# A change to a kernel

A Trainium2 kernel in raw Bass. Each change is traced through the code before it is run; then its result is given, and at the end why.

## The inputs

From the reference program:

~~~python
kernel_name = 'mk_sandwich_d2_jaxref_r8_966fe1'
~~~

The reference program's inputs, by name, type and shape:

~~~text
L0_attn_hidden_states: float32 [2, 512, 512]
L0_attn_W_in: float32 [2048, 512]
L0_attn_conv_w: float32 [1024, 4]
L0_attn_conv_b: float32 [1024]
L0_attn_W_x: float32 [64, 1024]
L0_attn_W_dt: float32 [1024, 32]
L0_attn_b_dt: float32 [1024]
L0_attn_A_log: float32 [1024, 16]
L0_attn_D: float32 [1024]
L0_attn_W_out: float32 [512, 1024]
L0_ffn_gate_qweight: int32 [64, 1376]
L0_ffn_gate_scales: float16 [4, 1376]
L0_ffn_gate_zeros: int32 [4, 172]
L0_ffn_up_qweight: int32 [64, 1376]
L0_ffn_up_scales: float16 [4, 1376]
L0_ffn_up_zeros: int32 [4, 172]
L0_ffn_down_qweight: int32 [172, 512]
L0_ffn_down_scales: float16 [11, 512]
L0_ffn_down_zeros: int32 [11, 64]
L1_attn_Wq: float32 [512, 16, 32]
L1_attn_bq: float32 [16, 32]
L1_attn_Wk: float32 [512, 16, 1]
L1_attn_bk: float32 [16, 1]
L1_attn_Wv: float32 [512, 16, 1]
L1_attn_bv: float32 [16, 1]
L1_ffn_gate_w: float32 [512, 8]
L1_ffn_up_w: float32 [512, 1024]
L1_ffn_down_w: float32 [1024, 512]
L1_ffn_fc1_w: float32 [512, 256]
L1_ffn_fc2_w: float32 [256, 512]
L1_ffn_expert_w: float32 [256, 256]
L1_ffn_ln_gamma: float32 [512]
L1_ffn_ln_beta: float32 [512]
~~~

## The kernel

This version passes the check below. Parts that the changes do not touch are left out, as marked.

~~~python
import numpy as np
import concourse.bass as bass
from concourse import mybir
from contextlib import ExitStack
F32 = mybir.dt.float32
F16 = mybir.dt.float16
F32R = mybir.dt.float32r
I32 = mybir.dt.int32
ALU = mybir.AluOpType
ACT = mybir.ActivationFunctionType
AX = mybir.AxisListType
P = 128
NB = 2
L = 512
NT = L // P
H = 512
KH = H // P
DIN = 1024
DC = DIN // P
NS = 16
R = 32
KCONV = 4
INTER = 1376
IC = -(-INTER // P)
IPAD = IC * P
DH = 16
NH = 32
# ... lines 28 to 30 left out
NE = 8
HCS = 4
DBS = 3
SG = 4
GN = NS // SG
QP = GN * KH // 2
NCH = NB * DC
NPAIR = NCH * QP
BIG = 1e30
TINY = 1e-20
# ... lines 41 to 44 left out
POOL_C = (1, 4, 6)
def on_pool(i):
    return i % QP in POOL_C
def dve_c(i):
# ... lines 49 to 61 stand in the diff
    if cc + 2 < NCH and s == (1 if cc == DT_LATE else 0):
        items += [("dt", cc + 2)]
    return items + SIDE.get((cc, s), [])
def pair_of(item):
    for cc in range(NCH):
        for s in range(GN):
            if item in side_work(cc, s):
                return cc * QP + 2 * s
# ... lines 70 to 76 stand in the diff
    items += [("tr", "ffn", 0, t) for t in range(NT)]
    items += [("out", 1, t) for t in range(NT)]
    for i in range(IC):
        items += [("g", 0, i), ("u", 0, i)]
        if i == IC - 1:
            items += [("tr", "ffn", 1, t) for t in range(NT)]
# ... lines 83 to 90 left out
    for b in range(NB):
# ... lines 92 to 94 left out
        for i in range(MI):
            items += [("up", b, i)]
            if b == 0 and i == 1:
                items += [("tr", "att", 1, t) for t in range(NT)]
            if b == 0 and i == 2:
                items += [("qkv", 1)]
            if b == 0 and i == MI - 1:
# ... lines 102 to 112 stand in the diff
          down_in, fc1_in, fc2_in, exp_in, gamma_in, beta_in, out):
    WORK = pe_order()
    LN = ln_order()
    NG = len(LN)
    XN = {}
    for item in WORK:
# ... lines 119 to 124 left out
    with ExitStack() as ctx:
        def sem(name):
            return ctx.enter_context(nc.semaphore(name))
# ... lines 128 to 130 left out
        def at(name, kb, shape, dt=F32):
            return nc.alloc_sbuf_tensor_at(name, [P, *shape], dt, offset=base + int(kb * KB))
        x = at("x", 0, [NB * NT, H])
        ident = at("ident", 16, [P])
        meanmat = at("meanmat", 16.5, [64])
        shift = at("shift", 16.75, [1], I32)
        epst = at("epst", 16.78125, [2])
        bst = at("bst", 16.8125, [NT, 6])
        mv = at("mv", 17, [NG, NT, 2])
        std = at("std", 18, [NG, NT])
        rstd = at("rstd", 18.5, [NG, NT])
# ... lines 142 to 147 left out
        mask = at("mask", 26.875, [SG])
        wx = at("wx", 20, [DC, 64])
        wdt = at("wdt", 22, [DIN])
        par = at("par", 26, [3, DC])
        convw = at("convw", 26.125, [DC, KCONV])
        aneg = at("aneg", 26.25, [KH, DC, GN])
        w_x = at("w_x", 27, [KH, DIN])
        w_g = at("w_g", 43, [KH, DIN])
# ... lines 156 to 158 left out
        rep_dt = at("rep_dt", 91, [2, KH, L])
        rep_du = at("rep_du", 107, [2, KH, L])
        u0 = at("u0", 123, [DC, L])
        u1 = at("u1", 139, [DC, L])
        u = [u0, u1]
        g = at("g", 155, [DC, L])
        gated = [g, u0]
        dbu = at("dbu", 171, [DBS, 2, L])
# ... lines 167 to 172 stand in the diff
        sq = at("sq", 201, [L])
        rr = at("rr", 201, [L])
        ssmn = at("ssmn", 203, [L])
        dt_t = at("dt_t", 205, [L])
        obuf = [at("obuf0", 195, [NT, H]), at("obuf1", 141, [NT, H])]
        zr = at("zr", 59, [IPAD // 8], I32)
        zi = at("zi", 60, [IPAD], I32)
        zs = at("zs", 66, [IPAD], F16)
        zo = at("zo", 69, [IPAD])
        zdr = at("zdr", 75, [H // 8], I32)
        zdi = at("zdi", 76, [H], I32)
        zds = at("zds", 78, [H], F16)
        zdo = at("zdo", 79, [H])
        shifts = at("shifts", 81, [8], I32)
# ... lines 187 to 236 left out
        lat_hi = at("lat_hi", 195, [LAT, L], F32R)
        lat_lo = at("lat_lo", 199, [LAT, L], F32R)
        eo_hi = at("eo_hi", 97, [LAT, L], F32R)
        eo_lo = at("eo_lo", 101, [LAT, L], F32R)
# ... lines 241 to 250 stand in the diff
        ld_b = [[sem(f"ld_b{b}_{n}") for n in range(GN)] for b in range(NB)]
        ld_c = [[sem(f"ld_c{b}_{n}") for n in range(GN)] for b in range(NB)]
        ld_rdt = [sem(f"ld_rdt{n}") for n in range(2)]
        ld_rdu = [sem(f"ld_rdu{n}") for n in range(2)]
        rep_stored = sem("rep_stored")
# ... lines 256 to 262 left out
        a_ready = sem("a_ready")
        work_ready = sem("work_ready")
# ... lines 265 to 269 left out
        conv_ready = sem("conv_ready")
        u_ready = sem("u_ready")
        sq_ready = sem("sq_ready")
        sq_taken = sem("sq_taken")
# ... lines 274 to 280 stand in the diff
        gate_copied = [sem(f"gate_copied{b}") for b in range(NB)]
        eps_ready = sem("eps_ready")
        exp_done = sem("exp_done")
        bmul_done = sem("bmul_done")
# ... lines 285 to 326 left out
        def bank(item):
            return psum[:, RING + ring(item)[0], :]
        def taken_sem(item):
            return taken[ring(item)[0]]
        def wait_work(eng, item):
            eng.wait_ge(work_ready, WORK[item] + 1)
        def wait_taken(eng, item):
            eng.wait_ge(taken_sem(item), ring(item)[1] + 1)
# ... lines 335 to 339 left out
        @block.sync
        def _(sp_):
            def load(dst, src, s):
                sp_.dma_start(dst, src).then_inc(s, 16)
# ... lines 344 to 372 stand in the diff
            sp_.wait_ge(z_stored, 32)
            def store_bc(b):
                sp_.wait_ge(ssmn_ready, b + 1)
                sp_.dma_start(bc_dram[b], ssmn[R:R + 2 * NS, :]).then_inc(bc_stored, 16)
                sp_.wait_ge(bc_stored, 16 * (b + 1))
            def load_b(b, n):
                if b:
                    sp_.wait_ge(bmul_done, (DC - 1) * QP + 2 * n + 2)
                load(bc[:, n, :], bc_dram[b:b + 1, SG * n:SG * (n + 1), :].broadcast_to([P // SG, SG, L]), ld_b[b][n])
            def load_c(b, n):
                if b:
                    wait_c(sp_, (DC - 1) * QP + 2 * n + 1)
# ... lines 385 to 395 stand in the diff
                for k in range(KH):
                    load(rep_dt[:, cc % 2, k, :], spread(rep_dram[0, cc], k), ld_rdt[cc % 2])
                if cc >= 2:
                    sp_.wait_ge(bmul_done, (cc - 1) * QP)
# ... lines 400 to 410 stand in the diff
                store_rep(cc)
                load_rep(cc)
                if cc == DC - 2:
                    wait_taken(sp_, ("x", 1, DC - 1))
# ... lines 415 to 441 left out
            wait_taken(sp_, ("out", 0, NT - 1))
# ... lines 443 to 488 left out
        def _(pe):
            def start(item):
                used = ring(item)[1]
                if used:
                    pe.wait_ge(taken_sem(item), used)
            def turn(layer, b, t, src):
# ... lines 495 to 498 left out
                for k in range(KH):
                    last = pe.transpose(bank(item)[:, k * P:(k + 1) * P], src[:, n, k * P:(k + 1) * P], ident[:])
                last.then_inc(work_ready, 1)
            def product(item, parts, rows=P, cols=slice(0, L)):
                for n, (lhsT, rhs) in enumerate(parts):
                    last = pe.matmul(bank(item)[0:rows, cols], lhsT, rhs, start=(n == 0), stop=(n == len(parts) - 1))
# ... lines 505 to 512 left out
            def ssm_first(c):
                pe.wait_ge(u_ready, c + 1)
                last = pe.matmul(psum[0:2 * R, 0, :], wx[:, c, :], u0[:, c, :], start=(c == 0), stop=(c == DC - 1))
                if c == DC - 1:
                    last.then_inc(ssm_ready, 1)
            def ssm_second():
# ... lines 519 to 521 left out
                product(item, [(wx[:, c, :], u1[:, c, :]) for c in range(DC)], rows=2 * R).then_inc(work_ready, 1)
            def ms_part(b):
                item = ("ms", b)
                start(item)
                pe.wait_ge(sq_ready, b + 1)
                product(item, [(meanmat[0:2 * R, :], sq[0:2 * R, :])], rows=2 * R).then_inc(work_ready, 1)
            def dt_part(cc):
# ... lines 529 to 532 left out
                product(item, [(wdt[0:2 * R + 1, c * P:(c + 1) * P], ssmn[0:2 * R + 1, :])]).then_inc(work_ready, 1)
            def gate_part(b, c):
                item = ("gate", b, c)
                start(item)
                product(item, [(w_g[:, k, c * P:(c + 1) * P], xT[:, k, :]) for k in range(KH)])\
                    .then_inc(work_ready, 1)
            def out_part(b, t):
                item = ("out", b, t)
                start(item)
                product(item, [(gated[b][:, c, t * P:(t + 1) * P], wout[:, c, :]) for c in range(DC)])\
                    .then_inc(work_ready, 1)
            def qkv_part(b):
                pe.wait_ge(ld_att, 16 * 7)
                pe.wait_ge(wq_done, 2)
                for t in range(NT):
                    wait_taken(pe, ("tr", "att", b, t))
                start(("qkv", b))
                for t in range(NT):
# ... lines 551 to 578 stand in the diff
            for cc in range(NCH):
                b, c = divmod(cc, DC)
                for s in range(GN):
                    for item in side_work(cc, s):
# ... lines 583 to 586 left out
                        if item[0] == "x":
                            if item[2] == 0:
                                for t in range(NT):
                                    wait_taken(pe, ("tr", "ssm", 1, t))
# ... lines 591 to 601 left out
                    if s == 0:
# ... lines 603 to 605 left out
                        for k in range(KH):
                            last = pe.matmul(y_rows(k), diag[:, k * P // KH:(k + 1) * P // KH], u[b][:, c, :],
                                             start=True, stop=False)
                        last.then_inc(diag_used, 1)
                    i = cc * QP + 2 * s
                    if cc == 0 and s == 0:
                        pe.wait_ge(stk_ready, 1)
                    wait_c(pe, i + 1)
                    for k in range(KH):
                        last = pe.matmul(y_rows(k), stk[:], hc[:, (i + k // 2) % HCS, k % 2, :], start=False,
# ... lines 616 to 622 left out
            for b in range(NB):
                for t in range(NT):
                    wait_taken(pe, ("tr", "ffn", b, t))
                def down(i):
# ... lines 627 to 633 left out
                    for t in range(NT):
                        cols = slice(t * P, (t + 1) * P)
                        for n, (v, w) in enumerate(halves(it_hi[:, k % 2, cols], it_lo[:, k % 2, cols],
                                                          d_hi[:, i, :], d_lo[:, i, :])):
                            last = pe.matmul(psum[:, t, :], v, w, start=(i == 0 and n == 0),
# ... lines 639 to 674 left out
            for b in range(NB):
# ... lines 676 to 718 left out
                def moe_down(i):
# ... lines 720 to 727 left out
                    for t in range(NT):
                        tok = slice(t * P, (t + 1) * P)
                        for n, (v, w) in enumerate(halves(h2_hi[:, k % 2, tok], h2_lo[:, k % 2, tok],
                                                          moe_w["down"][1][:, i, :], moe_w["down"][2][:, i, :])):
                            last = pe.matmul(psum[:, t, :], v, w, start=(i == 0 and n == 0),
# ... lines 733 to 757 left out
        def _(dve):
            n_chain = [0]
            def link(ins):
                n_chain[0] += 1
                ins.then_inc(dve_chain, 1)
                dve.wait_ge(dve_chain, n_chain[0])
            def stats(group, tiles):
                n = LN[group]
                for j, tile in enumerate(tiles):
                    last = dve.bn_stats(bst[:, j, :], tile)
                link(last)
                for j in range(len(tiles)):
                    last = dve.bn_aggr(mv[:, n, j, :], bst[:, j, :])
                last.then_inc(stats_ready, 1)
                dve.wait_ge(stats_ready, n + 1)
            def inv_std(group, tiles):
                n = LN[group]
                dve.wait_ge(std_ready, n + 1)
# ... lines 776 to 779 left out
            def x_tiles(b):
                return [x[:, b * NT + t, :] for t in range(NT)]
# ... lines 782 to 788 left out
            def conv(b, c):
                item = ("x", b, c)
                dve.wait_ge(conv_ready, b * DC + c + 1)
                a, src = u[b][:, c, :], bank(item)
                for j in range(1, KCONV):
                    last = dve.scalar_tensor_tensor(a[:, j:], src[:, 0:L - j],
# ... lines 795 to 798 left out
                last.then_inc(taken_sem(item), 1)
# ... lines 800 to 812 left out
            def times_c(i):
# ... lines 814 to 816 left out
                if i % (DC * QP) < QP:
                    dve.wait_ge(ld_c[i // (DC * QP)][n], 16)
                free_hc(i)
                dve.tensor_tensor(hc[:, i % HCS], psum[:, two, :],
                                  bc[:, GN + n, :].unsqueeze(1).broadcast_to([P, 2, L]), ALU.mult)\
                    .then_inc(cmul_done, 1)
            def dt_sum(cc):
                item = ("dt", cc)
# ... lines 825 to 832 stand in the diff
                dve.wait_ge(gate_done, b * 2 + c // 4 + 1)
                dve.tensor_tensor(gated[b][:, c, :], gated[b][:, c, :], psum[:, Y_BANK, :], ALU.mult)\
                    .then_inc(y_taken, 1)
            def normed_ssm(b):
                dve.wait_ge(rr_ready, b + 1)
                dve.tensor_tensor(ssmn[0:64, :], ssm[0:64, :], rr[0:64, :], ALU.mult).then_inc(ssmn_ready, 1)
            def out_add(b):
                group = ("out", b)
                for t in range(NT):
                    link(dve.tensor_scalar(obuf[b][:, t, :], obuf[b][:, t, :], mean_of(group, t),
                                           rstd_of(group, t), ALU.subtract, ALU.mult))
                    dve.tensor_tensor(x[:, b * NT + t, :], x[:, b * NT + t, :], obuf[b][:, t, :], ALU.add)\
                        .then_inc(out_done, 1)
# ... lines 846 to 869 stand in the diff
                                       shifts[0:rows, :].unsqueeze(1).broadcast_to([rows, n, 8]),
                                       ALU.logical_shift_right))
# ... lines 872 to 889 stand in the diff
                if not on_pool(i):
# ... lines 891 to 902 stand in the diff
                    normed_ssm(1)
                if i == pair_of(("out", 0, NT - 1)) + 4:
                    for t in range(NT):
                        wait_taken(dve, ("out", 0, t))
                    stats(("out", 0), [obuf[0][:, t, :] for t in range(NT)])
# ... lines 908 to 911 left out
                    stats(("ffn", 0), x_tiles(0))
# ... lines 913 to 915 left out
            def unpack(i):
# ... lines 917 to 922 left out
                dve.tensor_tensor(w_gu[s][:], q_gu[s][:], s_gu[s][:], ALU.mult).then_inc(q_done, 1)
                dve.tensor_tensor(w_d[s][:], q_d[s][:], s_d[s][:], ALU.mult).then_inc(q_done, 1)
# ... lines 925 to 927 left out
            def low_turned(b):
                for t in range(NT):
# ... lines 930 to 932 left out
                    dve.tensor_tensor(xf_lo[b][:, :, cols], bank(item).rearrange("p (k t) -> p k t", k=KH),
                                      xf_hi[b][:, :, cols], ALU.subtract).then_inc(taken_sem(item), 1)
# ... lines 935 to 955 left out
            def ffn_stats16(b):
                dve.wait_ge(y16_done, NT * (b + 1))
                n = LN[("ffn16", b)]
                for t in range(NT):
                    last = dve.bn_stats(bst[:, t, :], y16[:, t, :])
                link(last)
                for t in range(NT):
                    last = dve.bn_aggr(mv[:, n, t, :], bst[:, t, :])
# ... lines 964 to 998 left out
            def att_add(b):
                group = ("atto", b)
                inv_std(group, NT)
                for t in range(NT):
                    last = dve.tensor_scalar(on[:, t, :], num[:, t, :], mean_of(group, t), rstd_of(group, t),
                                             ALU.subtract, ALU.mult)
                link(last)
                for t in range(NT):
                    x3 = x[:, b * NT + t, :].rearrange("p (d h) -> p d h", d=DH)
                    last = dve.tensor_tensor(x3, x3, on[:, t, :].unsqueeze(2).broadcast_to([P, DH, NH]), ALU.add)
# ... lines 1009 to 1036 left out
                norm_tile("ffn", 0, t, xnc)
# ... lines 1038 to 1052 left out
                    stats(("ffn", 1), x_tiles(1))
# ... lines 1054 to 1064 left out
                    norm_tile("ffn", 1, 0, xnc)
                    norm_tile("ffn", 1, 1, xnc)
            norm_tile("ffn", 1, 2, xnc)
            norm_tile("ffn", 1, 3, xnc)
# ... lines 1069 to 1169 left out
        def _(act):
            n_chain = [0]
            def link(ins):
                n_chain[0] += 1
                ins.then_inc(act_chain, 1)
                act.wait_ge(act_chain, n_chain[0])
            def root(group, tiles):
                n = LN[group]
                act.wait_ge(stats_ready, n + 1)
                link(act.activation(std[:, n, 0:tiles], mv[:, n, 0:tiles, 1], ACT.Ln, bias=epst[:, 0:1]))
                act.activation(rstd[:, n, 0:tiles], std[:, n, 0:tiles], ACT.Exp, scale=-0.5)\
                    .then_inc(std_ready, 1)
            def root16(b):
                act.wait_ge(stats_ready, LN[("ffn16", b)] + 1)
                act.activation(ve16[:, b, :, 1], ve16[:, b, :, 0], ACT.Sqrt).then_inc(std_ready, 1)
            def take_turned(layer, b, t, dst):
                item = ("tr", layer, b, t)
                wait_work(act, item)
                act.copy(dst[:, :, t * P:(t + 1) * P], bank(item).rearrange("p (k t) -> p k t", k=KH))\
                    .then_inc(taken_sem(item), 1)
            def keep_gate(b, c):
                item = ("gate", b, c)
                wait_work(act, item)
                act.copy(gated[b][:, c, :], bank(item)).then_inc(taken_sem(item), 1)
            def silu_gates(b, h):
                part = slice(4 * h, 4 * h + 4)
                for c in range(4 * h, 4 * h + 4):
                    wait_taken(act, ("gate", b, c))
                act.activation(gated[b][:, part, :], gated[b][:, part, :], ACT.Silu).then_inc(gate_done, 1)
            def silu_u(h):
                part = slice(4 * h, 4 * h + 4)
                for c in range(4 * h, 4 * h + 4):
                    wait_taken(act, ("x", 1, c))
                act.activation(u1[:, part, :], u1[:, part, :], ACT.Silu).then_inc(u_ready, 1)
            def conv_tap(b, c):
                item = ("x", b, c)
                wait_work(act, item)
                act.activation(u[b][:, c, :], bank(item), ACT.Identity, bias=par[:, 0, c:c + 1],
                               scale=convw[:, c, KCONV - 1:KCONV]).then_inc(conv_ready, 1)
            def conv_silu(c):
                wait_taken(act, ("x", 0, c))
                act.activation(u0[:, c, :], u0[:, c, :], ACT.Silu).then_inc(u_ready, 1)
# ... lines 1212 to 1226 stand in the diff
                act.activation(rr[0:64, :], bank(item)[0:64, :], ACT.Ln, bias=epst[0:64, 1:2])\
                    .then_inc(taken_sem(item), 1)
                wait_taken(act, item)
                act.activation(rr[0:64, :], rr[0:64, :], ACT.Exp, scale=-0.5).then_inc(rr_ready, 1)
# ... lines 1231 to 1238 stand in the diff
            def sp_log(cc):
                act.activation(dt_t[:], dt_t[:], ACT.Ln, bias=1.0).then_inc(sp_ready, 1)
            def d_matrix(cc):
                if cc:
# ... lines 1243 to 1248 left out
                        act.wait_ge(scan_done, i - 1)
                    else:
                        act.wait_ge(cmul_done, dve_c(i - 2))
            def decay(i):
# ... lines 1253 to 1260 stand in the diff
                                          scale=aneg[:, k, c, n:n + 1])
                last.then_inc(exp_done, 1)
            def take_out(b, t):
                item = ("out", b, t)
                wait_work(act, item)
# ... lines 1266 to 1300 stand in the diff
                    late = cc == DT_LATE
                    if q == 3 + late:
                        sp_abs(cc + 2)
                    if q == 4 + late:
                        sp_exp(cc + 2)
                    if q == 5 + late:
                        sp_log(cc + 2)
                for t in range(NT):
                    if i == pair_of(("tr", "ssm", 1, t)) + 3:
                        take_turned("ssm", 1, t, xT)
                    if i == pair_of(("out", 0, t)) + 4:
                        take_out(0, t)
                for c in range(DC):
                    if i == pair_of(("x", 1, c)) + 4:
# ... lines 1315 to 1327 stand in the diff
                if i == pair_of(("x", 1, 7)) + 6:
                    silu_u(1)
                if i == pair_of(("gate", 1, 3)) + 6:
# ... lines 1331 to 1337 stand in the diff
                    root(("out", 0), NT)
                if i == pair_of(("out", 0, NT - 1)) + 14:
                    root(("ffn", 0), NT)
            def high_weights(i):
                act.wait_ge(w_done, 2 * (i + 1))
                act.copy(gu_hi[:, i, :], w_gu[i % 3][:]).then_inc(whi_done, 1)
                act.copy(d_hi[:, i, :], w_d[i % 3][:]).then_inc(whi_done, 1)
# ... lines 1345 to 1356 left out
            def high_moe_weights(load_no, n, names):
                act.wait_ge(ld_moe[load_no], 16 * 3)
                for name in names:
                    w, w_hi, _ = moe_w[name]
                    act.copy(w_hi[:], w[:]).then_inc(mw_hi[n], 1)
            def high_moe_chunk(load_no, n, name, k):
                act.wait_ge(ld_moe[load_no], 16)
                w, w_hi, _ = moe_w[name]
                act.copy(w_hi[:, k], w[:, k]).then_inc(mw_hi[n], 1)
# ... lines 1366 to 1455 left out
            for b in range(NB):
# ... lines 1457 to 1467 left out
                for t in range(NT):
                    item = ("routed", b, t)
                    wait_work(act, item)
                    act.activation(rt[b][:, t, :], bank(item), ACT.Identity, scale=rw[:, b, t:t + 1])\
                        .then_inc(taken_sem(item), 1)
# ... lines 1473 to 1475 left out
                for i in range(MI):
# ... lines 1477 to 1492 left out
                    elif i == 1:
                        for t in range(NT):
                            root(("moeo", 0, t), 1)
            for name in ("moei", "moeo"):
                for t in range(NT):
                    root((name, 1, t), 1)
        @block.gpsimd
# ... lines 1500 to 1518 stand in the diff
                                   bc[:, n, :].unsqueeze(1).broadcast_to([P, 2, L]), ALU.mult).then_inc(bmul_done, 1)
            def times_c(i):
                n = i % QP // 2
                pool.wait_ge(scan_done, i + 1)
                if i % (DC * QP) < QP:
                    pool.wait_ge(ld_c[i // (DC * QP)][n], 16)
# ... lines 1525 to 1532 stand in the diff
                cc, q = divmod(i, QP)
                if on_pool(i):
# ... lines 1535 to 1540 stand in the diff
                s = i % 3
                pool.wait_ge(q_done, 2 * i + 2)
                pool.tensor_tensor(w_gu[s][:], w_gu[s][:], z_gu[s][:], ALU.subtract).then_inc(w_done, 1)
                pool.tensor_tensor(w_d[s][:], w_d[s][:], z_d[s][:], ALU.subtract).then_inc(w_done, 1)
# ... lines 1545 to 1551 left out
            def add_out(b, tiles):
                for t in tiles:
                    k = b * NT + t
                    pool.wait_ge(yn_done, k + 1)
                    pool.tensor_tensor(x[:, k, :], x[:, k, :], rt[b][:, t, :], ALU.add).then_inc(x_done, 1)
# ... lines 1557 to 1580 left out
def kernel(**inputs):
# ... lines 1582 to 1605 left out
    arrays = {
# ... lines 1607 to 1610 left out
        "shifts_in": np.tile(np.arange(8, dtype=np.int32) * 4, (P, 1)),
# ... lines 1612 to 1647 left out
~~~

## The check

Each version is built for the chip and then run in the instruction-level simulator with its race detector on. The run must end, and the outputs must be finite and agree with the reference within bounds. A version can fail by a data race, a semaphore race, a deadlock, NaN or inf, wrong values, a read of memory that it has not written, or a refusal by the build. The simulator fills memory that was never written with NaN and refuses most reads of bytes that still belong to an earlier tile.

## Change 1, to the kernel above

~~~diff
--- before.py
+++ after.py
@@ -49,13 +49,16 @@
     return sum(not on_pool(j) for j in range(i + 1))
 def pool_c(i):
     return sum(on_pool(j) for j in range(i + 1))
-SIDE = {(0, 1): [("tr", "ssm", 1, 0), ("tr", "ssm", 1, 1)], (0, 2): [("tr", "ssm", 1, 2), ("tr", "ssm", 1, 3)],
-        (0, 3): [("x", 1, 0)], (1, 1): [("x", 1, 1)], (1, 3): [("x", 1, 2)], (2, 1): [("x", 1, 3)],
-        (2, 3): [("x", 1, 4)], (3, 1): [("x", 1, 5)], (3, 3): [("x", 1, 6)], (4, 1): [("x", 1, 7)],
+SIDE = {(0, 1): [("gate", 0, 4)], (0, 2): [("gate", 0, 5)], (0, 3): [("gate", 0, 6)],
+        (1, 1): [("gate", 0, 7), ("tr", "ssm", 1, 0), ("tr", "ssm", 1, 1)],
+        (1, 2): [("tr", "ssm", 1, 2), ("tr", "ssm", 1, 3)], (1, 3): [("x", 1, 0)], (2, 1): [("x", 1, 1)],
+        (2, 2): [("x", 1, 2)], (2, 3): [("x", 1, 3)], (3, 1): [("x", 1, 4)], (3, 2): [("x", 1, 5)],
+        (3, 3): [("x", 1, 6)], (4, 1): [("x", 1, 7)],
         (4, 3): [("gate", 1, 0)], (5, 1): [("ssm", 1)], (5, 2): [("gate", 1, 1)], (5, 3): [("ms", 1)],
         (6, 2): [("gate", 1, 2)], (6, 3): [("gate", 1, 3)], (7, 1): [("gate", 1, 4)], (7, 2): [("gate", 1, 5)],
         (7, 3): [("gate", 1, 6)], (8, 0): [("gate", 1, 7)], (8, 1): [("out", 0, 0)], (8, 3): [("out", 0, 1)],
         (9, 1): [("out", 0, 2)], (9, 3): [("out", 0, 3)]}
+GATES_FIRST = 4
 DT_LATE = DC - 2
 def side_work(cc, s):
     items = []
@@ -70,7 +73,8 @@
     return None
 def pe_order():
     items = [("tr", "ssm", 0, t) for t in range(NT)] + [("x", 0, c) for c in range(DC)]
-    items += [("ms", 0), ("gate", 0, 0), ("dt", 0), ("dt", 1)] + [("gate", 0, c) for c in range(1, DC)]
+    items += [("gate", 0, 0), ("ms", 0), ("gate", 0, 1), ("dt", 0), ("dt", 1)]
+    items += [("gate", 0, c) for c in range(2, GATES_FIRST)]
     for cc in range(NCH):
         for s in range(GN):
             items += side_work(cc, s)
@@ -102,11 +106,12 @@
                 items += [("tr", "moe", 1, t) for t in range(NT)]
     return {item: n for n, item in enumerate(items)}
 def ln_order():
-    groups = [("ssm", 0), ("ssm", 1), ("out", 0), ("ffn", 0), ("out", 1), ("ffn", 1)]
+    groups = [("ssm", 1), ("out", 0), ("ffn", 0), ("out", 1), ("ffn", 1)]
     for b in range(NB):
         groups += [("ffn16", b), ("att", b), ("atto", b), ("moe", b)]
     for b in range(NB):
         groups += [("moei", b, t) for t in range(NT)] + [("moeo", b, t) for t in range(NT)]
+    groups += [("ssm", 0)]
     return {g: n for n, g in enumerate(groups)}
 def build(nc, x_in, ident_in, meanmat_in, shift_in, shifts_in, w_in, conv_in, par_in, alog_in, wx_in, wdt_in,
           wout_in, qgu_in, qd_in, sgu_in, zgu_in, sd_in, zd_in, wq_in, wkv_in, bq_in, bkv_in, gate_in, up_in,
@@ -167,6 +172,8 @@
         al4 = at("al4", 171, [KH, DC, NS])
         am4 = at("am4", 173, [KH, DC, NS])
         du_t = at("du_t", 183, [L])
+        sel = at("sel", 185, [P // SG, SG])
+        sel1 = at("sel1", 185.5, [P // SG])
         xT = at("xT", 187, [KH, L])
         xn = at("xn", 195, [2, H])
         ssm = at("ssm", 199, [L])
@@ -241,10 +248,12 @@
         rt = [at("rt0", 35, [NT, H]), at("rt1", 171, [NT, H])]
         psum = ctx.enter_context(nc.psum_tensor("psum", [P, 8, L], F32))
         Y_BANK, RING = 4, 5
-        ld_x = [sem(f"ld_x{b}") for b in range(NB)]
+        ld_xt = [sem(f"ld_xt{t}") for t in range(NT)]
+        ld_x1 = sem("ld_x1")
+        ld_ident = sem("ld_ident")
         ld_const = sem("ld_const")
         ld_z = sem("ld_z")
-        ld_wx = [sem(f"ld_wx{k}") for k in range(KH)]
+        ld_wx = [sem(f"ld_wx{h}") for h in range(2)]
         ld_wg = sem("ld_wg")
         ld_ssmw = sem("ld_ssmw")
         ld_wout = sem("ld_wout")
@@ -274,7 +283,14 @@
         rr_ready = sem("rr_ready")
         ssmn_ready = sem("ssmn_ready")
         sp_ready = sem("sp_ready")
-        dt_ready = sem("dt_ready")
+        first_stats = sem("first_stats")
+        first_std = sem("first_std")
+        sel_ready = sem("sel_ready")
+        du0_ready = sem("du0_ready")
+        spread_done = sem("spread_done")
+        spread_dt = sem("spread_dt")
+        spread_du = sem("spread_du")
+        reset_done = sem("reset_done")
         dut_ready = sem("dut_ready")
         bias_ready = sem("bias_ready")
         stk_ready = sem("stk_ready")
@@ -344,29 +360,34 @@
             def spread(src, k):
                 return src[k * P // KH:(k + 1) * P // KH, :].rearrange("d n -> d () n")\
                     .broadcast_to([P // SG, SG, src.shape[1]])
-            load(x[:, 0:NT, :], x_in[0:L, :].rearrange("(t p) n -> p t n", p=P), ld_x[0])
-            load(ident[:], ident_in, ld_const)
+            for t in range(NT):
+                load(x[:, t, :], x_in[t * P:(t + 1) * P, :], ld_xt[t])
+                if t == 0:
+                    load(ident[:], ident_in, ld_ident)
+            def load_wx(h):
+                part = slice(h * DIN // 2, (h + 1) * DIN // 2)
+                load(w_x[:, :, part], w_in[:, part].rearrange("(k p) n -> p k n", p=P), ld_wx[h])
+            load_wx(0)
+            load(convw[:], conv_in.rearrange("p (c k) -> p c k", c=DC), ld_const)
+            load(par[:], par_in.rearrange("p (c k) -> p c k", c=3), ld_const)
+            load_wx(1)
+            load(wx[:], wx_in.rearrange("p (c k) -> p c k", c=DC), ld_ssmw)
             load(meanmat[0:64, :], meanmat_in, ld_const)
             load(shift[:], shift_in, ld_const)
-            load(convw[:], conv_in.rearrange("p (c k) -> p c k", c=DC), ld_const)
-            load(par[:], par_in.rearrange("p (c k) -> p c k", c=3), ld_const)
+            load(zr[0:2 * KH, :], zgu_in, ld_z)
+            load(zs[0:2 * KH, :], sgu_in, ld_z)
+            load(zdr[0:IC, :], zd_in, ld_z)
+            load(zds[0:IC, :], sd_in, ld_z)
+            load(shifts[:], shifts_in, ld_z)
             for k in range(KH):
                 load(al4[:, k].rearrange("p c n -> p (c n)"), spread(alog_in, k), ld_const)
-            for k in range(KH):
-                load(w_x[:, k, :], w_in[k * P:(k + 1) * P, 0:DIN], ld_wx[k])
-            load(wx[:], wx_in.rearrange("p (c k) -> p c k", c=DC), ld_ssmw)
+            load(w_g[:], w_in[:, DIN:2 * DIN].rearrange("(k p) n -> p k n", p=P), ld_wg)
             load(wdt[0:R, :], wdt_in, ld_ssmw)
             for c in range(DC):
                 sp_.dma_start(wdt[2 * R:2 * R + 1, c * P:(c + 1) * P],
                               par_in[:, DC + c:DC + c + 1].rearrange("p o -> o p"),
                               allow_slow_non_contiguous=True).then_inc(ld_ssmw, 16)
-            load(zr[0:2 * KH, :], zgu_in, ld_z)
-            load(zs[0:2 * KH, :], sgu_in, ld_z)
-            load(zdr[0:IC, :], zd_in, ld_z)
-            load(zds[0:IC, :], sd_in, ld_z)
-            load(shifts[:], shifts_in, ld_z)
-            load(x[:, NT:2 * NT, :], x_in[L:2 * L, :].rearrange("(t p) n -> p t n", p=P), ld_x[1])
-            load(w_g[:], w_in[:, DIN:2 * DIN].rearrange("(k p) n -> p k n", p=P), ld_wg)
+            load(x[:, NT:2 * NT, :], x_in[L:2 * L, :].rearrange("(t p) n -> p t n", p=P), ld_x1)
             sp_.wait_ge(z_done, 2)
             sp_.dma_start(zgu_dram, zo[0:2 * KH, :]).then_inc(z_stored, 16)
             sp_.dma_start(zd_dram, zdo[0:IC, :]).then_inc(z_stored, 16)
@@ -385,11 +406,11 @@
                 a = NS + SG * n
                 load(bc[:, GN + n, :], bc_dram[b:b + 1, a:a + SG, :].broadcast_to([P // SG, SG, L]), ld_c[b][n])
             def store_rep(cc):
-                sp_.wait_ge(dut_ready, 2 * cc + 1)
+                sp_.wait_ge(dut_ready, 2 * cc - 1)
                 sp_.dma_start(rep_dram[1, cc], du_t[:]).then_inc(rep_stored, 16)
-                sp_.wait_ge(dut_ready, 2 * cc + 2)
+                sp_.wait_ge(dut_ready, 2 * cc)
                 sp_.dma_start(rep_dram[0, cc], dt_t[:]).then_inc(rep_stored, 16)
-                sp_.wait_ge(rep_stored, 32 * (cc + 1))
+                sp_.wait_ge(rep_stored, 32 * cc)
             def load_rep(cc):
                 if cc >= 2:
                     sp_.wait_ge(exp_done, (cc - 1) * QP)
@@ -400,11 +421,7 @@
                 for k in range(KH):
                     load(rep_du[:, cc % 2, k, :], spread(rep_dram[1, cc], k), ld_rdu[cc % 2])
             store_bc(0)
-            load_b(0, 0)
-            load_c(0, 0)
-            store_rep(0)
-            load_rep(0)
-            for n in range(1, GN):
+            for n in range(GN):
                 load_b(0, n)
                 load_c(0, n)
             for cc in range(1, DC):
@@ -551,28 +568,52 @@
                     last = product(("qkv", b), [(xTa[b][:, k, t * P:(t + 1) * P], wqkv[:, k, :]) for k in range(KH)],
                                    cols=slice(t * QKV, (t + 1) * QKV))
                 last.then_inc(work_ready, 1)
-            pe.wait_ge(ld_const, 16 * 9)
+            pe.wait_ge(ld_ident, 16)
             for t in range(NT):
                 turn("ssm", 0, t, xn)
             for t in range(NT):
                 wait_taken(pe, ("tr", "ssm", 0, t))
-            for k in range(KH):
-                pe.wait_ge(ld_wx[k], 16)
+            def spread_chunk(src):
+                for k in range(KH):
+                    rows = slice(k * P // KH, (k + 1) * P // KH)
+                    last = pe.matmul(psum[:, k, :], sel[rows].rearrange("p d j -> p (d j)"), src[rows, :],
+                                     start=True, stop=True)
+                last.then_inc(spread_done, 1)
+            def gate_half(b, c, h):
+                item = ("gate", b, c)
+                if h == 0:
+                    start(item)
+                for k in range(2 * h, 2 * h + 2):
+                    last = pe.matmul(bank(item), w_g[:, k, c * P:(c + 1) * P], xT[:, k, :], start=(k == 0),
+                                     stop=(k == KH - 1))
+                if h == 1:
+                    last.then_inc(work_ready, 1)
             for c in range(DC):
+                if c % 4 == 0:
+                    pe.wait_ge(ld_wx[c // 4], 16)
                 x_part(0, c)
                 if c == 2:
                     pe.wait_ge(ld_ssmw, 16 * (2 + DC))
                 if c >= 2:
                     ssm_first(c - 2)
             ssm_first(DC - 2)
-            ssm_first(DC - 1)
-            ms_part(0)
             pe.wait_ge(ld_wg, 16)
             gate_part(0, 0)
+            ssm_first(DC - 1)
+            pe.wait_ge(ld_const, 16 * 8)
+            ms_part(0)
+            gate_half(0, 1, 0)
             pe.wait_ge(bias_ready, 2)
             dt_part(0)
             dt_part(1)
-            for c in range(1, DC):
+            gate_half(0, 1, 1)
+            pe.wait_ge(sel_ready, 1)
+            wait_taken(pe, ("dt", 0))
+            spread_chunk(dt_t)
+            pe.wait_ge(du0_ready, 1)
+            pe.wait_ge(spread_dt, 2)
+            spread_chunk(du_t)
+            for c in range(2, GATES_FIRST):
                 gate_part(0, c)
             def y_rows(k):
                 return psum[k * P // KH:(k + 1) * P // KH, Y_BANK, :]
@@ -825,8 +866,6 @@
                 dve.wait_ge(sp_ready, cc + 1)
                 dve.scalar_tensor_tensor(dt_t[:], bank(item), 0.0, dt_t[:], ALU.max, ALU.add)\
                     .then_inc(taken_sem(item), 1)
-                wait_taken(dve, item)
-                dve.nop().then_inc(dt_ready, 1)
             def take_y(cc):
                 b, c = divmod(cc, DC)
                 dve.wait_ge(nsum_done, GN * (cc + 1))
@@ -846,24 +885,30 @@
                 dve.wait_ge(out_done, NT * (b + 1))
             dve.memset(epst[:, 0:1], EPS).then_inc(eps_ready, 1)
             dve.memset(epst[:, 1:2], EPS_RMS).then_inc(eps_ready, 1)
-            dve.wait_ge(ld_x[0], 16)
-            stats(("ssm", 0), x_tiles(0))
-            inv_std(("ssm", 0), NT)
-            for t in range(NT):
+            def first_of(t):
+                dve.wait_ge(ld_xt[t], 16)
+                link(dve.bn_stats(bst[:, t, :], x[:, t, :]))
+                dve.bn_aggr(mv[:, LN[("ssm", 0)], t, :], bst[:, t, :]).then_inc(first_stats, 1)
+            def first_norm(t):
+                dve.wait_ge(first_stats, t + 1)
+                dve.wait_ge(first_std, t + 1)
                 norm_tile("ssm", 0, t, xn)
+            first_of(0)
+            first_of(1)
+            first_norm(0)
+            first_of(2)
+            first_norm(1)
+            first_of(3)
+            first_norm(2)
+            first_norm(3)
             dve.memset(ssmn[64:65, :], 1.0).then_inc(bias_ready, 1)
             dve.memset(wdt[R:2 * R, :], 0.0).then_inc(bias_ready, 1)
-            dve.wait_ge(ld_const, 16 * 9)
+            dve.wait_ge(ld_ident, 16)
+            link(dve.tensor_reduce(sel1[:], ident[:].rearrange("p (k d) -> p d k", k=KH), AX.X, ALU.add))
+            dve.tensor_copy(sel[:], sel1[:].unsqueeze(2).broadcast_to([P, P // SG, SG])).then_inc(sel_ready, 1)
             dve.tensor_reduce(mask[:], ident[:].rearrange("p (d j) -> p j d", j=SG), AX.X, ALU.add)
             link(dve.tensor_reduce(stk[:], ident[:].rearrange("p (d j) -> p d j", j=SG), AX.X, ALU.add))
-            link(dve.tensor_tensor(am4[:].rearrange("p k c n -> p (k c n)").rearrange("p (m j) -> p m j", j=SG),
-                                   al4[:].rearrange("p k c n -> p (k c n)").rearrange("p (m j) -> p m j", j=SG),
-                                   mask[:].unsqueeze(1).broadcast_to([P, KH * DC * GN, SG]), ALU.mult))
-            dve.tensor_reduce(aneg[:].rearrange("p k c g -> p (k c g)"),
-                              am4[:].rearrange("p k c n -> p (k c n)").rearrange("p (m j) -> p m j", j=SG),
-                              AX.X, ALU.add).then_inc(stk_ready, 1)
-            dve.wait_ge(ld_z, 16 * 5)
-            for words, rows, width, scales, raw, done in ((zr, 2 * KH, IPAD, zs, zi, zo), (zdr, IC, H, zds, zdi, zdo)):
+            def zero_points(words, rows, width, scales, raw, done):
                 n = width // 8
                 link(dve.tensor_tensor(raw[0:rows, :].rearrange("p (a b) -> p a b", b=8),
                                        words[0:rows, :].unsqueeze(2).broadcast_to([rows, n, 8]),
@@ -872,18 +917,44 @@
                 link(dve.tensor_scalar(raw[0:rows, :], raw[0:rows, :], 15, None, ALU.bitwise_and))
                 dve.scalar_tensor_tensor(done[0:rows, :], raw[0:rows, :], 1.0, scales[0:rows, :], ALU.add,
                                          ALU.mult).then_inc(z_done, 1)
+            def own_decay():
+                flat = am4[:].rearrange("p k c n -> p (k c n)").rearrange("p (m j) -> p m j", j=SG)
+                link(dve.tensor_tensor(flat,
+                                       al4[:].rearrange("p k c n -> p (k c n)").rearrange("p (m j) -> p m j", j=SG),
+                                       mask[:].unsqueeze(1).broadcast_to([P, KH * DC * GN, SG]), ALU.mult))
+                dve.tensor_reduce(aneg[:].rearrange("p k c g -> p (k c g)"), flat, AX.X, ALU.add)\
+                    .then_inc(stk_ready, 1)
             for c in range(DC):
+                if c == 0:
+                    dve.wait_ge(ld_const, 16 * 8)
                 conv(0, c)
-            dve.wait_ge(ld_x[1], 16)
-            stats(("ssm", 1), x_tiles(1))
+                if c == 1:
+                    dve.wait_ge(ld_z, 16 * 5)
+                    zero_points(zr, 2 * KH, IPAD, zs, zi, zo)
+                if c == 2:
+                    zero_points(zdr, IC, H, zds, zdi, zdo)
+                if c == 3:
+                    own_decay()
+                if c == 5:
+                    dve.wait_ge(ld_x1, 16)
+                    stats(("ssm", 1), x_tiles(1))
+            def spread_out(dst, done):
+                dve.tensor_copy(dst[:, 0, 2:4, :], psum[:, 2:4, :]).then_inc(done, 1)
+            dve.wait_ge(sq_ready, 1)
+            link(dve.tensor_copy(ssm[0:64, :], psum[0:64, 0, :]))
             normed_ssm(0)
+            dve.wait_ge(a_ready, 1)
+            dve.tensor_scalar(aneg[:], aneg[:], -1.0, -TINY, ALU.mult, ALU.min).then_inc(a_ready, 1)
             inv_std(("ssm", 1), NT)
             norm_tile("ssm", 1, 0, xn)
             norm_tile("ssm", 1, 1, xn)
-            dve.wait_ge(a_ready, 1)
-            dve.tensor_scalar(aneg[:], aneg[:], -1.0, -TINY, ALU.mult, ALU.min).then_inc(a_ready, 1)
             dt_sum(0)
-            dt_sum(1)
+            wait_taken(dve, ("dt", 0))
+            dve.tensor_tensor(du_t[:], dt_t[:], u0[:, 0, :], ALU.mult).then_inc(du0_ready, 1)
+            dve.wait_ge(spread_done, 1)
+            spread_out(rep_dt, spread_dt)
+            dve.wait_ge(spread_done, 2)
+            spread_out(rep_du, spread_du)
             for i in range(NPAIR):
                 cc, q = divmod(i, QP)
                 scan(i)
@@ -891,12 +962,14 @@
                     times_c(i)
                 if cc and q == 1:
                     take_y(cc - 1)
+                if i == 1:
+                    dt_sum(1)
                 if cc + 2 < NCH and q == (6 if cc == DT_LATE else 5):
                     dt_sum(cc + 2)
                 for c in range(DC):
                     if i == pair_of(("x", 1, c)) + 4:
                         conv(1, c)
-                if i == 3:
+                if i == pair_of(("tr", "ssm", 1, 0)) + 2:
                     norm_tile("ssm", 1, 2, xn)
                     norm_tile("ssm", 1, 3, xn)
                 if i == pair_of(("ms", 1)) + 2:
@@ -1212,15 +1285,15 @@
             def square(b):
                 if b == 0:
                     act.wait_ge(ssm_ready, 1)
+                    act.activation(sq[0:64, :], psum[0:64, 0, :], ACT.Square).then_inc(sq_ready, 1)
                 else:
-                    wait_work(act, ("ssm", 1))
-                src = psum[0:64, 0, :] if b == 0 else bank(("ssm", 1))[0:64, :]
-                act.copy(ssm[0:64, :], src).then_inc(sq_taken, 1)
-                last = act.activation(sq[0:64, :], src, ACT.Square).then_inc(sq_ready, 1)
-                if b:
-                    act.wait_ge(sq_ready, b + 1)
-                    act.wait_ge(sq_taken, b + 1)
-                    act.nop().then_inc(taken_sem(("ssm", 1)), 1)
+                    item = ("ssm", 1)
+                    wait_work(act, item)
+                    act.copy(ssm[0:64, :], bank(item)[0:64, :]).then_inc(sq_taken, 1)
+                    act.activation(sq[0:64, :], bank(item)[0:64, :], ACT.Square).then_inc(sq_ready, 1)
+                    act.wait_ge(sq_ready, 2)
+                    act.wait_ge(sq_taken, 1)
+                    act.nop().then_inc(taken_sem(item), 1)
             def inv_rms(b):
                 item = ("ms", b)
                 wait_work(act, item)
@@ -1231,8 +1304,11 @@
             def sp_abs(cc):
                 item = ("dt", cc)
                 wait_work(act, item)
-                if cc:
-                    act.wait_ge(rep_stored, 32 * cc)
+                if cc == 1:
+                    act.wait_ge(spread_done, 1)
+                    act.wait_ge(du0_ready, 1)
+                if cc > 1:
+                    act.wait_ge(rep_stored, 32 * (cc - 1))
                 link(act.activation(dt_t[:], bank(item), ACT.Abs))
             def sp_exp(cc):
                 link(act.activation(dt_t[:], dt_t[:], ACT.Exp, scale=-1.0))
@@ -1253,8 +1329,12 @@
                 cc, q = divmod(i, QP)
                 c, n = cc % DC, q // 2
                 free_pair(i)
-                if q == 0:
-                    act.wait_ge(ld_rdt[cc % 2], 16 * KH * (cc // 2 + 1))
+                if i == 0:
+                    act.wait_ge(reset_done, 1)
+                if i == 1:
+                    act.wait_ge(spread_du, 2)
+                if cc and q == 0:
+                    act.wait_ge(ld_rdt[cc % 2], 16 * KH * ((cc + 1) // 2))
                 for e in range(2):
                     k = 2 * (q % 2) + e
                     last = act.activation(psum[:, 2 * (i % 2) + e, :], rep_dt[:, cc % 2, k, :], ACT.Exp,
@@ -1266,35 +1346,50 @@
                 act.copy(obuf[b][:, t, :], bank(item)).then_inc(taken_sem(item), 1)
             act.preload_act_table_set(LOG_EXP)
             act.wait_ge(eps_ready, 2)
-            root(("ssm", 0), NT)
-            for t in range(NT):
+            def first_root(t):
+                n = LN[("ssm", 0)]
+                act.wait_ge(first_stats, t + 1)
+                link(act.activation(std[:, n, t:t + 1], mv[:, n, t, 1:2], ACT.Ln, bias=epst[:, 0:1]))
+                act.activation(rstd[:, n, t:t + 1], std[:, n, t:t + 1], ACT.Exp, scale=-0.5).then_inc(first_std, 1)
+            first_root(0)
+            first_root(1)
+            first_root(2)
+            take_turned("ssm", 0, 0, xT)
+            first_root(3)
+            for t in range(1, NT):
                 take_turned("ssm", 0, t, xT)
+            act.wait_ge(ld_const, 16 * 8)
             conv_tap(0, 0)
             for c in range(DC):
                 if c + 1 < DC:
                     conv_tap(0, c + 1)
                 conv_silu(c)
+            square(0)
             act.preload_act_table_set(LOG_EXP)
+            inv_rms(0)
+            keep_gate(0, 0)
             act.wait_ge(stk_ready, 1)
             act.activation(aneg[:], aneg[:], ACT.Exp).then_inc(a_ready, 1)
             d_matrix(0)
-            square(0)
-            inv_rms(0)
             root(("ssm", 1), NT)
-            keep_gate(0, 0)
             sp_abs(0)
             sp_exp(0)
             sp_log(0)
             keep_gate(0, 1)
-            sp_abs(1)
-            sp_exp(1)
-            sp_log(1)
+            act.wait_ge(spread_done, 1)
+            act.copy(rep_dt[:, 0, 0:2, :], psum[:, 0:2, :]).then_inc(spread_dt, 1)
+            act.wait_ge(spread_done, 2)
+            act.copy(rep_du[:, 0, 0:2, :], psum[:, 0:2, :]).then_inc(spread_du, 1)
             act.wait_ge(a_ready, 2)
             for i in range(NPAIR):
                 cc, q = divmod(i, QP)
                 decay(i)
-                if i < DC - 2:
-                    keep_gate(0, i + 2)
+                if i == 1:
+                    sp_abs(1)
+                    sp_exp(1)
+                    sp_log(1)
+                if i in (2, 3):
+                    keep_gate(0, i)
                 if q == 4 and cc + 1 < NCH:
                     d_matrix(cc + 1)
                 if cc + 2 < NCH:
@@ -1315,13 +1410,15 @@
                         conv_tap(1, c)
                     if i == pair_of(("gate", 1, c)) + 4:
                         keep_gate(1, c)
+                    if c >= GATES_FIRST and i == pair_of(("gate", 0, c)) + 3:
+                        keep_gate(0, c)
                 if i == pair_of(("ssm", 1)) + 4:
                     square(1)
                 if i == pair_of(("ms", 1)) + 3:
                     inv_rms(1)
                 if i == 7:
                     silu_gates(0, 0)
-                if i == 2 * QP + 1:
+                if i == 2 * QP + 4:
                     silu_gates(0, 1)
                 if i == pair_of(("x", 1, 3)) + 6:
                     silu_u(0)
@@ -1331,7 +1428,7 @@
                     silu_gates(1, 0)
                 if i == pair_of(("gate", 1, 7)) + 6:
                     silu_gates(1, 1)
-                if i in (7, 2 * QP + 1, pair_of(("x", 1, 3)) + 6, pair_of(("x", 1, 7)) + 6,
+                if i in (7, 2 * QP + 4, pair_of(("x", 1, 3)) + 6, pair_of(("x", 1, 7)) + 6,
                          pair_of(("gate", 1, 3)) + 6, pair_of(("gate", 1, 7)) + 6):
                     act.preload_act_table_set(LOG_EXP)
                 if i == pair_of(("out", 0, NT - 1)) + 6:
@@ -1500,19 +1597,23 @@
         def _(pool):
             def dt_times_u(cc):
                 b, c = divmod(cc, DC)
-                pool.wait_ge(dt_ready, cc + 1)
-                if cc:
-                    pool.wait_ge(rep_stored, 32 * cc)
+                wait_taken(pool, ("dt", cc))
+                if cc == 1:
+                    pool.wait_ge(spread_done, 2)
+                if cc > 1:
+                    pool.wait_ge(rep_stored, 32 * (cc - 1))
                 pool.tensor_tensor(du_t[:], dt_t[:], u[b][:, c, :], ALU.mult).then_inc(dut_ready, 1)
-                pool.wait_ge(dut_ready, 2 * cc + 1)
+                pool.wait_ge(dut_ready, 2 * cc - 1)
                 pool.memset(dt_t[:, 0:1], BIG).then_inc(dut_ready, 1)
             def times_b(i):
                 cc, q = divmod(i, QP)
                 n, k = q // 2, 2 * (q % 2)
                 if i >= DBS:
                     pool.wait_ge(scan_done, i - DBS + 1)
-                if q == 0:
-                    pool.wait_ge(ld_rdu[cc % 2], 16 * KH * (cc // 2 + 1))
+                if i == 0:
+                    pool.wait_ge(spread_du, 2)
+                if cc and q == 0:
+                    pool.wait_ge(ld_rdu[cc % 2], 16 * KH * ((cc + 1) // 2))
                 if cc % DC == 0 and q % 2 == 0:
                     pool.wait_ge(ld_b[cc // DC][n], 16)
                 pool.tensor_tensor(dbu[:, i % DBS], rep_du[:, cc % 2, k:k + 2, :],
@@ -1525,8 +1626,8 @@
                 pool.tensor_tensor(hc[:, i % HCS], hc[:, i % HCS],
                                    bc[:, GN + n, :].unsqueeze(1).broadcast_to([P, 2, L]), ALU.mult)\
                     .then_inc(pmul_done, 1)
-            dt_times_u(0)
-            dt_times_u(1)
+            pool.wait_ge(spread_dt, 2)
+            pool.memset(rep_dt[:, 0, :, 0:1], BIG).then_inc(reset_done, 1)
             for i in range(DBS):
                 times_b(i)
             for i in range(NPAIR):
@@ -1535,6 +1636,8 @@
                     times_c(i)
                 if i + DBS < NPAIR:
                     times_b(i + DBS)
+                if i == 1:
+                    dt_times_u(1)
                 if cc + 2 < NCH and q == (7 if cc == DT_LATE else 6):
                     dt_times_u(cc + 2)
             for i in range(IC):
~~~

### Trace

**Step 1. Hunks in order.**
- SIDE: gates 0/4..7 move beside the pairs, and the `tr ssm 1` items move to (1,1) and (1,2).
- `pe_order`: the early order is now gate 0/0, ms, gate 0/1, dt 0, dt 1, gates 2 and 3.
- `ln_order`: ("ssm", 0) goes last.
- Buffers: `sel` at 185 KB and `sel1` at 185.5 KB.
- Semaphores: per-tile `ld_xt`, `ld_x1`, `ld_ident`, two `ld_wx`, `first_*`, `sel_ready`, `du0_ready`, `spread_*`, `reset_done`. `dt_ready` goes.
- Sync: loads reordered, chunk 0 no longer stored, counts shifted by one chunk.
- PE: `spread_chunk` on banks 0..3; `gate_half` splits gate 0/1 around dt 0 and dt 1.
- DVE: per-tile first norms, selector, zero points between convs, ssm copy, `spread_out`, later norms and `dt_sum(1)`.
- ACT: `square(0)`, spread copies, new `keep_gate` positions.
- Pool: chunk 0 reset, `dt_times_u` from chunk 1.

**Step 2. Space.** `du_t` covers 183..185 KB. `sel` is 32·4·4 = 512 B, so 185..185.5; `sel1` is 128 B. `xT` starts at 187. `dbu` ends at 171+12 = 183. Nothing printed overlaps.

**Step 3. Load counts.** `ld_const` receives convw, par, meanmat, shift and four al4 loads: 8, and the printed waits are 16*8. `ld_z` receives 5 and the wait is 16*5. `ld_ssmw` receives wx, wdt and 8 bias rows: 10 = 2+DC. All are full counts, as the Trainium skill's DMA page requires of a semaphore that DMAs share. ACT reads ident only in `d_matrix(0)` or later, behind `stk_ready`, which follows DVE's `ld_ident` wait.

**Step 4. Selector.** `sel1[p,d]` sums `ident[p, 32k+d]` over k, giving 1 where p%32 = d. Copied over j, `sel[rows]` as [32,128] sends source row 32k+d to output rows 4d..4d+3, which is what `spread` did. The row tiles start at 0, 32, 64, 96 and go to four different banks, so no two row tiles share a bank. `link` orders `sel1` before `sel`.

**Step 5. Is bank 0 free when the dt spread writes it?** ACT squares it and gives `sq_ready`. DVE waits `sq_ready`, copies it with `link`, and only later takes dt 0. PE waits `wait_taken(("dt", 0))`. The chain covers both readers.

**Step 6. Spread hand-over.** ACT copies banks 0,1 and DVE banks 2,3. PE waits `spread_dt` 2 before the du spread. ACT's `decay(1)` waits `spread_du` 2 before writing banks 2,3. Pool waits `spread_dt` 2, resets column 0 and gives `reset_done`, which `decay(0)` awaits. `times_b(0)` waits `spread_du` 2. These orders hold.

**Step 7. Shifted counts.** Chunk 1: du gives `dut_ready` 1, memset gives 2; the store waits 2·1-1 = 1, then 2, then `rep_stored` 32. Chunk 2 goes in slot 0 with its first loads: 64 = 16·4·(3//2). Chunk 3, slot 1: 128. Chunk 15, slot 1: 16·4·8 = 512, the eighth use. Consistent. `sp_abs(1)` waits for the PE and DVE readers of `dt_t`.

**Step 8. Does `work_ready` still name the right item?** `wait_work` waits for `WORK[item] + 1`. Four turns are 0..3 and x items 4..11. Then gate 0/0 = 12, ms = 13, gate 0/1 = 14, dt 0 = 15, dt 1 = 16, so gate 0/1 is awaited at 15.
PE issues `gate_half(0, 1, 0)`, which gives no increment. Then `dt_part(0)` brings the count from 14 to 15, `dt_part(1)` to 16, and `gate_half(0, 1, 1)` to 17. Increments follow issue order, not WORK order.

**Step 9. Who relies on each value?** `sp_abs(0)` waits for 16. That value comes with dt 1, later than dt 0, so its read is safe. `sp_abs(1)` waits for 17 and is safe too. `keep_gate(0, 1)` waits for 15, which is dt 0's completion. At that point the matmuls for k = 2 and 3 into gate 0/1's bank need not have run.

**Step 10. Does anything else order that read?** ACT between `sp_abs(0)` and `keep_gate(0, 1)` runs only `sp_exp(0)` and `sp_log(0)`. The highest PE value already awaited is 16, still before the second gate half. The `spread_done` wait would cover it, since the spread follows that half on PE, but it stands after `keep_gate(0, 1)`. So `act.copy(gated[b][:, c, :], bank(item))` and PE's last two accumulating matmuls touch one PSUM bank with nothing ordering them. The Trainium skill's PSUM page calls a TensorE write beside a ScalarE read of one bank and quadrant a collision. An early copy would take half of the k sum.

**Step 11. Side work at (1,1).** `side_work` puts dt 3 first, then gate 0/7, tr 1/0, tr 1/1: four items for at most three ring banks (5..7). `ring` itself is left out. With round-robin use, tr 1/1 reuses dt 3's bank and waits until dt 3 is taken, which DVE does in `dt_sum(3)` at i = 13 (q = 5).
DVE at i = 10+2 = 12 runs `norm_tile("ssm", 1, 3, xn)`. `xn` has two slots, so this tile needs tr 1/1 already transposed; that wait is in left-out lines. Under that reading DVE at 12 waits for PE, and PE waits for DVE at 13. This is a probable deadlock, met at chunk 1.

**Step 12. Remaining places.** The first stats use their own semaphores, so ("ssm", 1) at index 0 suits `stats_ready` 1. `sq_taken` now counts only batch 1 and the wait is 1. Pool's BIG reset replaces the `dt_t` memset for chunk 0.

**Step 13. Weighing.** Two faults stand. The gate 0/1 read is unordered on printed lines and falls in the prologue, before pair 0. The ring cycle rests partly on left-out lines and comes around pair 12. With the race detector on, the prologue race should be reported first. The remaining doubt is whether the detector treats a wait already exceeded by the actual count as ordering the later half; the run would then reach the cycle.

Verdict before the run: it fails with a data race (chance of passing: 6 in 100).

### Result

The version failed with a data race.

~~~text
PsumBankConflict: PSUM bank conflict (core 0): Activation READ(psum) and the earlier PE WRITE(psum) both use PSUM bank 7, partitions 0-31, and nothing orders them: the earlier instruction is PE instruction #67 and engine Activation is only synchronized with PE instructions through #65.
Prior Instruction I-726 :  PE Matmult out=[dt.float32@psum_set+3584:[[4096, 128], [1, 512]]] in=[dt.float32@xT_86_set+1536:[[2048, 128], [1, 512]], dt.float32@w_g_71_set+3200:[[4096, 128], [1, 128]]] start_tensor_calc=False stop_tensor_calc=True tile_size=(128, 128) tile_position=(0, 0)  update:S[work_ready]++1
Current Instruction I-5092 : ACT TensorCopy wait:S[work_ready]>=15 out=[dt.float32@g_79_set+512:[[4096, 128], [1, 512]]] in=[dt.float32@psum_set+3584:[[4096, 128], [1, 512]]]  update:S[taken_2]++1
~~~

## Trying a fix

Steps 8 to 10 found it: `keep_gate(0, 1)` is the Activation read of bank 7 behind `work_ready` 15, which leaves PE #67, the last gate 0/1 matmul, unordered. A later PE signal must precede that read. Step 11's likely ring cycle also needs its norms after `dt_sum(3)`.

~~~diff
--- before.py
+++ after.py
@@ -970,5 +970,5 @@
                     if i == pair_of(("x", 1, c)) + 4:
                         conv(1, c)
-                if i == pair_of(("tr", "ssm", 1, 0)) + 2:
+                if i == pair_of(("tr", "ssm", 1, 0)) + 3:
                     norm_tile("ssm", 1, 2, xn)
                     norm_tile("ssm", 1, 3, xn)
@@ -1376,7 +1376,7 @@
             sp_exp(0)
             sp_log(0)
-            keep_gate(0, 1)
             act.wait_ge(spread_done, 1)
             act.copy(rep_dt[:, 0, 0:2, :], psum[:, 0:2, :]).then_inc(spread_dt, 1)
+            keep_gate(0, 1)
             act.wait_ge(spread_done, 2)
             act.copy(rep_du[:, 0, 0:2, :], psum[:, 0:2, :]).then_inc(spread_du, 1)
~~~

`spread_done` 1 follows both gate halves on PE, so the moved copy is ordered. Neither spread needs gate 0/1 taken, and gate 0/2 starts after them, so no cycle arises. At pair 13 `dt_sum(3)` stands before the two norms and frees the bank for tr 1/1; ACT takes it after `sp_log(3)`, and PE needs to have finished only pair 9. Left-out waits and other buffer lifetimes remain the risk. Chance of passing: 77 in 100.

The patched version failed with a data race.

~~~text
RaceCondition: Single-core race (core 0)
WRITE(psum) without proper synchronization with prior op READ(psum) which is Activation instruction #42, but this WRITE is only synchronized with Activation instructions through #40.
Prior Instruction I-5096 : ACT TensorCopy wait:S[spread_done]>=2 out=[dt.float32@rep_du_76_set:[[4096, 128], [1, 1024]]] in=[dt.float32@psum_set:[[4096, 128], [1, 1024]]]  update:S[spread_du]++1
Current Instruction I-5099 : ACT Activation wait:S[reset_done]>=1 out=[dt.float32@psum_set:[[4096, 128], [1, 512]]] in=[dt.float32@rep_dt_75_set:[[4096, 128], [1, 512]], 0, dt.float32@aneg_69_set:[[128, 128], [1, 1]], 0] func=ActivationFunctionType.Exp 
~~~

### A second try, on top of the first

The first fault is gone, and another that it hid now shows. Activation #42 is `act.copy(rep_du[:, 0, 0:2, :], psum[:, 0:2, :])`, which reads banks 0 and 1; the current write is the first `Exp` of `decay(0)`, into bank 0. The change makes `decay(0)` wait only for `reset_done`. Pool gives that after `spread_dt` 2, which covers Activation #40, the `rep_dt` copy, but neither the moved gate copy nor #42. The `spread_du` wait stands at i == 1, too late for `decay(0)`. Program order on ACT does not satisfy the detector, so step 6 held only for `decay(1)`. A repair must make `decay(0)` wait for #42. Waiting for `spread_du` 2 at i == 0 does so with the existing semaphore and still covers `decay(1)`.

~~~diff
--- before.py
+++ after.py
@@ -1332,5 +1332,4 @@
                 if i == 0:
                     act.wait_ge(reset_done, 1)
-                if i == 1:
                     act.wait_ge(spread_du, 2)
                 if cc and q == 0:
~~~

`spread_du` 2 counts ACT's own copy and DVE's, so both readers of banks 0 to 3 are finished before `decay(0)` writes. Neither copy depends on any decay, so the earlier wait closes no cycle, and `decay(1)` inherits it. No count changes. The run had not reached the pairs: the ring order around pair 13, the left-out waits and other same-engine accesses to reused buffers are still untried, which keeps the chance moderate. Chance of passing: 76 in 100.

The patched version passed the check.

The run confirms both orders; the version was not run on a chip. The patch cures the faults. It orders a little more than the second message asks: `decay(0)` now also waits for DVE's copy. "held only for `decay(1)`" is false: step 6's `reset_done` and `times_b(0)` orders held too. "had not reached the pairs" is false: `decay(0)` is pair 0. The norm hunk guesses at left-out waits, and no run tested it alone. `pe_order` still misplaces gate 0/1, so `sp_abs(0)` waits for dt 1.

## Why change 1 failed

`wait_work` waits for `WORK[item] + 1`, so it is sound only if the item's own increment is among the first `WORK[item] + 1` that PE gives. Increments in the order of `pe_order` ensure that; an increment that comes earlier than its listed place makes the wait longer, as for dt 0. Before the change `gate_part` issued each gate whole, in its listed place, so list and increments agreed.

The patch leaves the list as it is and puts the gate copy behind `spread_done`, which PE gives after both gate halves.

The second fault has its own rule: the detector wants ACT's write of a bank to stand behind a wait or an explicit drain that covers ACT's earlier read of the same bytes, and `reset_done` covers on ACT only what Pool's own wait for `spread_dt` 2 covered. Before the change no spread copies read banks 0 and 1, and `decay(0)` waited for `ld_rdt`.

A chip is exposed to the first fault too: the Trainium skill's PSUM page makes a TensorE write beside a ScalarE read of one bank and quadrant a collision, and an early copy would miss products. The Exp and Ln before the copy may hide this; not run. For the second fault the message shows only what the detector asks: both accesses are ACT's own, in program order, and whether a chip would go wrong without the wait was not tested.

The trace in hindsight. The forecast was right, and steps 8 to 10 decided it.

The orders that step 6 lists do hold, but it leaves one out: for `decay(0)` it checks `reset_done` for the `rep_dt` reset but not ACT's own `rep_du` read of banks 0 and 1. The second run showed that, so step 13's "Two faults stand" leaves this fault out.

Step 11 is false in "`side_work` puts dt 3 first" and "four items": `s == (1 if cc == DT_LATE else 0)` with `DT_LATE` 6 places dt 3 at (1,0), so (1,1) holds three. The four are still consecutive in WORK, so tr 1/1 reuses dt 3's bank if the ring is round-robin; bank 7 for item 14 fits that. Its likely cycle, `norm_tile` at 12 against `dt_sum(3)` at 13, rests on left-out waits, and no run reached it unmended. In the patched version the norms come at 13, after `dt_sum(3)` in the same pass of the loop, so that cycle is absent.

The first result settles step 13's doubt about how the detector treats a passed count.

To carry over. When an item's work is split around other items and waits use a position in an order table, recount which instruction raises the shared counter to each awaited value; no item may be listed ahead of the place of its own increment, unless its reader has a later signal. Then check each reused bank against the same engine's own last read.
